# A change to a kernel

A Trainium2 kernel in raw Bass. Each change is traced through the code before it is run; then its result is given, and at the end why.

## The inputs

From the reference program:

~~~python
kernel_name = 'mk_conv_seq_d2_conv_nchw64_r2_2a6a9c'
~~~

The reference program's inputs, by name, type and shape:

~~~text
x: float32 [8, 32, 128, 128]
L0_conv_conv_w: float32 [72, 32]
L0_conv_bn_gamma: float32 [72]
L0_conv_bn_beta: float32 [72]
L0_conv_bn_mean: float32 [72]
L0_conv_bn_var: float32 [72]
L0_conv_lamb_l: float32 [32]
L0_conv_lamb_h: float32 [32]
L0_conv_inside_all: float32 [32, 1, 1]
L1_conv_w1: float32 [32, 32, 20, 20]
~~~

## The kernel

This version passes the check below. Parts that the changes do not touch are left out, as marked.

~~~python
from contextlib import ExitStack
import numpy as np
import concourse.bass as bass
from concourse import mybir
N, C, H = 8, 32, 128
MODES = 20
# ... lines 7 to 20 stand in the diff
NF = MODES + 1
TRIPLES = 11
BPAD = 32
# ... lines 24 to 47 stand in the diff
def column(s, b):
    return b if s == 0 else (MODES - b) % MODES
def gaussian():
    k = np.exp(-0.5 * np.arange(-REACH, REACH + 1, dtype=np.float32) ** 2)
    return (k / k.sum()).astype(np.float64)
def blur_matrix(n):
    k = gaussian()
    m = np.zeros((n, n))
# ... lines 56 to 59 left out
def constants():
    th = 2 * np.pi / H
    h = np.arange(H)
# ... lines 63 to 99 stand in the diff
                        for dj in (-1, 0, 1):
                            t = (di + 1) * 3 + dj + 1
                            k = g * ea ** di * eb ** dj
                            d[t, j, 0, s, q, b], d[t, j, 1, s, q, b] = k.real, k.imag
                            if di:
                                r = 0 if di < 0 else 2
# ... lines 106 to 112 stand in the diff
                        parts = [(r, ea ** di), (2 + r, -1j * ea ** di)]
                        if di:
                            parts.append((4 + (0 if di < 0 else 2) + r, 1 if di < 0 else ea))
                        for k, z in parts:
# ... lines 117 to 123 stand in the diff
        tw[0, 0, b], tw[0, 1, b] = np.cos(th * h * b), -np.sin(th * h * (b + 1))
        tw[1, 0, b], tw[1, 1, b] = -np.sin(th * h * b), -np.cos(th * h * (b + 1))
    rows = blur_matrix(H)
    tw = (tw.reshape(128, H) @ rows.T)[:, kept] * (0.5 / (H * H))
    tw[:, HALF] = 0
    lh = np.zeros((3, 128, H))
    for s in range(3):
        for a in range(MODES + 1):
# ... lines 132 to 141 stand in the diff
    wide[:, O_LH:O_TURN] = lh.transpose(1, 0, 2).reshape(128, -1)
    for s in range(S):
# ... lines 144 to 162 stand in the diff
    def view(ap, *dims):
        return bass.AP(tensor=ap.tensor, offset=ap.offset, ap=[ap.ap[0], *[list(d) for d in dims]])
    def from_(n, least):
        return not isinstance(n, int) or n >= least
    ctx = ExitStack()
    with ctx:
        def sb(name, shape):
            return ctx.enter_context(nc.sbuf_tensor(name, shape, fp32))
        def sem(name):
# ... lines 172 to 200 stand in the diff
        idle = sb("idle", [128, 256])
        mixin = sb("mixin", [128, Q * MODES, J, 3, N])
        mixed = sb("mixed", [Q * C, N, S * J, BPAD])
        modes = sb("modes", [128, 2, (C + 1) * NF + 1])
# ... lines 205 to 220 stand in the diff
            sem, ("zeroed", "mixin_dve", "mixin_act", "mix_done", "mixed_act", "mixed_dve"))
        gaps_zero, turned, modes_act, modes_dve, t_done, cols_act, cols_dve = map(
            sem, ("gaps_zero", "turned", "modes_act", "modes_dve", "t_done", "cols_act", "cols_dve"))
        f_done, rows_act, rows_dve = map(sem, ("f_done", "rows_act", "rows_dve"))
        out_first, out_done = sem("out_first"), [sem(f"out_done{i}") for i in range(2)]
# ... lines 226 to 232 stand in the diff
        CHUNKS = [(s, t, (6 if t == 0 else (5 if s < 2 else 4))) for t in (0, 6) for s in range(3)]
# ... lines 234 to 243 stand in the diff
            def load_images(n, u, lo, hi):
                return sp.dma_start(view(x_ring[:, u, lo * H:lo * H + 1], (H, hi - lo), (1, H)),
                                    by_row[n, :, lo:hi, :])
            def load(n, u, half):
                if from_(n, 2):
                    sp.wait_ge(s1_done, (n - 2) * NG1 + (half + 1) * NG1 // 2)
                load_images(n, u, half * HC, (half + 1) * HC).then_inc(x_in[2 * u + half], 16)
            sp.dma_start(k_wide[:, 0:O_BAS], wide[:, 0:O_BAS]).then_inc(consts_in, 16)
            load_images(0, 0, 0, G1).then_inc(x_first, 16)
            load_images(0, 0, G1, HC).then_inc(x_in[0], 16)
            load(0, 0, 1)
# ... lines 255 to 262 stand in the diff
                for half in range(2):
                    load(n, n % 2, half)
                if n < 4:
                    cut = slice((n - 2) * part, (n - 1) * part)
                    sp.dma_start(w_sb[:, cut, :], mix_w[:, cut, :]).then_inc(weights_in[n - 2], 16)
            def store(n, u, lo, hi, placed):
                sp.wait_ge(rows_act, n * ROUND + placed)
                sp.wait_ge(rows_dve, n * ROUND + placed)
                dst = out[bass.ds(n, 1), lo:hi, :, :]
                sp.dma_start(dst.rearrange("a c h w -> h (a c) w"), rows[:, u, lo:hi, :]
                             ).then_inc(out_done[u], 16)
            for s in range(3):
                sp.wait_ge(rows_dve if s == 1 else rows_act, PLACED[s])
                sp.dma_start(out[0, s:FIRST:3, :, :].rearrange("c h w -> h c w"), rows[:, 0, s:FIRST:3, :]
# ... lines 277 to 280 left out
            with sp.Fori(1, N // 2) as it:
                for u in range(2):
                    store(it * 2 + u, u, 0, FIRST, PLACED[1])
                    store(it * 2 + u, u, FIRST, C, ROUND)
            sp.wait_ge(out_first, 32)
            for u in range(2):
                sp.wait_ge(out_done[u], 32 * (N // 2))
        @block.tensor
        def _(pe):
# ... lines 290 to 383 stand in the diff
            pe.wait_ge(parts_done, N)
            keep_busy(8)
            for half in weights_in:
                pe.wait_ge(half, 16)
            pe.wait_ge(mixin_dve, 1)
            pe.wait_ge(mixin_act, 1)
            for b in range(MODES):
                for q in range(Q):
                    at = (b % 8) * 2 * J * N
                    for s in range(S):
                        last = nc.tensor.matmul(
                            view(ps[q * C:(q + 1) * C, B_MIX + b // 8, at:at + 1], (1, 2 * J * N)),
                            w_sb[:, (s * Q + q) * MODES + b, :],
                            mixin[:, q * MODES + b, :, 1 - s:3 - s, :], start=(s == 0), stop=(s == 1))
                if b % 8 == 7 or b == MODES - 1:
                    last.then_inc(mix_done, 1)
            def turn(n):
                if from_(n, 1):
                    pe.wait_ge(modes_act, n)
                    pe.wait_ge(modes_dve, n)
                for s in range(S):
                    for j in range(J):
# ... lines 406 to 409 left out
                        size = len(here) * C
                        for quad in range(4):
                            to = a + quad % 2
                            bank, slot = (0, to) if to < LOWER else (1, to - LOWER)
                            last = nc.tensor.matmul(
                                ps[32 * quad:32 * quad + 32, B_TURN + bank, slot * C:slot * C + size],
                                mixed[:, n, s * J + j, :],
                                k_wide[0:Q * C, O_TURN + (s * Q + first) * C:O_TURN + (s * Q + first) * C + size],
                                start=True, stop=True)
                last.then_inc(turned, 1)
# ... lines 420 to 425 left out
            def to_columns(n, u):
                for t in range(TRIPLES):
                    for half in (slice(0, 64), slice(64, 128)):
                        last = nc.tensor.matmul(ps[half, B_T + t // 6, (t % 6) * NW:(t % 6 + 1) * NW],
                                                modes[half, u, 3 * t * NF:3 * t * NF + 64],
                                                k_wide[half, O_TW:O_TW + NW], start=True, stop=True)
                    if t in (5, TRIPLES - 1):
                        last.then_inc(t_done, 1)
# ... lines 434 to 465 left out
        def place_modes(copy, bank, u):
            lo, size = (0, LOWER) if bank == 0 else (LOWER, NF - LOWER)
            return copy(view(modes[:, u, lo:lo + 1], (NF, C), (1, size)),
                        view(ps[:, B_TURN + bank, 0:1], (1, C), (C, size)))
        def place_rows(copy, k, u):
            s, t, nt = CHUNKS[k]
            return copy(view(rows[:, u, 3 * t + s, 0:1], (3 * H, nt), (H - HALF, 2), (1, HALF)),
                        view(ps[:, B_F[k % 3], 0:1], (NW, nt), (HALF, 2), (1, HALF)))
        def unmix(copy, bank):
            b0, nb = bank * 8, min(8, MODES - bank * 8)
            copy(view(mixed[:, 0, 0, b0:b0 + 1], (BPAD, J), (S * J * BPAD, N), (1, nb)),
                 view(ps[0:Q * C, B_MIX + bank, 0:1], (2 * N, J), (1, N), (2 * J * N, nb)))
            skip = 0
            if bank == 0:
                skip = 1
                copy(view(mixed[:, 0, J, 0:1], (BPAD, J), (S * J * BPAD, N)),
                     view(ps[0:Q * C, B_MIX, N:N + 1], (2 * N, J), (1, N)))
            first, at = MODES - b0 - skip, N + skip * 2 * J * N
            return copy(view(mixed[:, 0, J, first:first + 1], (BPAD, J), (S * J * BPAD, N), (-1, nb - skip)),
                        view(ps[0:Q * C, B_MIX + bank, at:at + 1], (2 * N, J), (1, N), (2 * J * N, nb - skip)))
        def place_parts(copy, j):
            part = slice(C * j, C * j + C)
            return copy(view(mixin[part, 0, j, 0, 0:1], (N, 2), (J * 3 * N, Q * MODES), (1, N)),
                        view(acc[part, 0, 0:1], (Q * MODES, 2), (1, Q * MODES), (PLANE, N)))
        def place_minus_odd(j):
            part = slice(C * j, C * j + C)
            return nc.scalar.mul(view(mixin[part, 0, j, 2, 0:1], (J * 3 * N, Q * MODES), (1, N)),
# ... lines 493 to 542 stand in the diff
                last = place_minus_odd(j)
            last.then_inc(mixin_act, 1)
            act.wait_ge(mix_done, 1)
            unmix(nc.scalar.copy, 0)
            act.wait_ge(mix_done, 3)
            unmix(nc.scalar.copy, 2).then_inc(mixed_act, 1)
            def modes_step(n, u):
                act.wait_ge(turned, n + 1)
                if from_(n, 2):
                    act.wait_ge(t_done, n * 2 - 2)
                place_modes(nc.scalar.copy, 0, u).then_inc(modes_act, 1)
            def cols_step(n, u):
                act.wait_ge(t_done, n * 2 + 1)
                nc.scalar.copy(cols[:, u, 0:6, :], ps[:, B_T, 0:6 * NW]).then_inc(cols_act, 1)
            def rows_step(n, u, it, chunks):
                if from_(it, 1) and chunks[0] < 3:
                    act.wait_ge(out_done[u], it * 32)
                for k in chunks:
                    act.wait_ge(f_done, n * 6 + k + 1)
                    place_rows(nc.scalar.copy, k, u).then_inc(
                        rows_act, PLACED[k] - (PLACED[k - 2] if k >= 2 else 0))
            def write_step(n, u, it):
                rows_step(n, u, it, (0, 2))
                cols_step(n + 1, 1 - u)
                modes_step(n + 2, u)
                rows_step(n, u, it, (4,))
# ... lines 569 to 574 left out
            with act.Fori(1, N // 2 - 1) as it:
                for u in range(2):
                    write_step(it * 2 + u, u, it)
            rows_step(N - 2, 0, N // 2 - 1, (0, 2))
            cols_step(N - 1, 1)
            rows_step(N - 2, 0, N // 2 - 1, (4,))
            rows_step(N - 1, 1, N // 2 - 1, (0, 2, 4))
        @block.vector
# ... lines 583 to 686 stand in the diff
                    acc[:, int(k), :], view(parts[:, 1, 0, 0:1], (1, PLANE)), float(share[k]), acc[:, int(k), :],
                    op0=ALU.mult, op1=ALU.add)
            last.then_inc(last_share, 1)
            dve.wait_ge(last_share, 1)
            dve.wait_ge(zeroed, 2)
# ... lines 692 to 698 stand in the diff
            last.then_inc(gaps_zero, 1)
            dve.wait_ge(mix_done, 2)
            unmix(nc.vector.tensor_copy, 1).then_inc(mixed_dve, 1)
            def modes_step(n, u):
                dve.wait_ge(turned, n + 1)
                if from_(n, 2):
                    dve.wait_ge(t_done, n * 2 - 2)
                place_modes(nc.vector.tensor_copy, 1, u).then_inc(modes_dve, 1)
            def cols_step(n, u):
                dve.wait_ge(t_done, n * 2 + 2)
                nc.vector.tensor_copy(cols[:, u, 6:TRIPLES, :],
                                      ps[:, B_T + 1, 0:(TRIPLES - 6) * NW]).then_inc(cols_dve, 1)
            def rows_step(n, u, it, chunks):
                if from_(it, 1) and chunks[0] < 3:
                    dve.wait_ge(out_done[u], it * 32)
# ... lines 714 to 717 left out
            def write_step(n, u, it):
                rows_step(n, u, it, (1,))
                cols_step(n + 1, 1 - u)
                modes_step(n + 2, u)
                rows_step(n, u, it, (3, 5))
# ... lines 723 to 728 left out
            with dve.Fori(1, N // 2 - 1) as it:
                for u in range(2):
                    write_step(it * 2 + u, u, it)
# ... lines 732 to 736 left out
        def _(pool):
            tt = nc.gpsimd.tensor_tensor
            nc.gpsimd.memset(mixin[:, :, :, :, :], 0.0)
            nc.gpsimd.memset(mixed[:, :, :, :], 0.0).then_inc(zeroed, 1)
            nc.gpsimd.memset(modes[:, :, :], 0.0)
            nc.gpsimd.memset(rows[:, :, :, :], 0.0).then_inc(zeroed, 1)
# ... lines 743 to 749 stand in the diff
                if not from_(n, 1):
                    tt(acc[:, :, :], src, weight, ALU.mult).then_inc(acc_done, 1)
                    return
                pool.wait_ge(acc_done, n)
                tt(spread[:, lo:, :], src, weight, ALU.mult).then_inc(spread_done, 1)
                pool.wait_ge(spread_done, n)
                tt(acc[:, lo:, :], acc[:, lo:, :], spread[:, lo:, :], ALU.add).then_inc(acc_done, 1)
            spread_step(0, 0)
            with pool.Fori(0, N // 2 - 2) as it:
                for m, u in ((it * 2 + 1, 1), (it * 2 + 2, 0)):
                    spread_step(m, u)
            spread_step(N - 3, 1)
            spread_step(N - 2, 0)
# ... lines 763 to 788 stand in the diff
    nc = bacc.Bacc("TRN2", target_bir_lowering=False, num_devices=1)
    args = [nc.dram_tensor(k, a.shape, mybir.dt.from_np(a.dtype), kind="ExternalInput").ap()
            for k, a in arrays.items()]
    out = nc.dram_tensor("out", (N, C, H, H), mybir.dt.float32, kind="ExternalOutput").ap()
    hartley_conv_kernel(nc, *args, out)
    result = run_bass_kernel_spmd(nc, [arrays], core_ids=[0])
    return result.results[0]["out"]
~~~

## The check

Each version is built for the chip and then run in the instruction-level simulator with its race detector on. The run must end, and the outputs must be finite and agree with the reference within bounds. A version can fail by a data race, a semaphore race, a deadlock, NaN or inf, wrong values, a read of memory that it has not written, or a refusal by the build. The simulator fills memory that was never written with NaN and refuses most reads of bytes that still belong to an earlier tile.

## Change 1, to the kernel above

~~~diff
--- before.py
+++ after.py
@@ -7,14 +7,17 @@
 GROUPS, TAPS = 8, 9
 J, Q, S = 4, 3, 2
 SQ = S * Q
-NP = SQ * 2 * J + 2 * J
-NU = 2 * MODES + 4
-NEDGE = 2 * (S * MODES + 1)
-NDATA = SQ * NU + 2 * NEDGE
+IDX = SQ + 2
+FN = 32
+YC = 2 * FN
 KT = TAPS + 1
-KROWS = KT * J
+KROWS = GROUPS * TAPS + 2
+KPAD = 80
 PLANE = SQ * MODES
-ND, NA, NB = 2 * PLANE, 3 * SQ * 8, 4 * PLANE
+NB1 = MODES + 1
+WIDE = SQ * NB1
+ND, NA, NB = 2 * WIDE, 3 * SQ * 8, 4 * WIDE
+NTAB = ND + NA + NB
 NTERM = 9
 HALF = 33
 NW = 2 * HALF
@@ -24,24 +27,17 @@
 REACH = 4
 LOWER = 12
 O_LT = 0
-O_ID = 64
-O_RU = O_ID + 128
-O_RE = O_RU + S * 2 * NU
-O_BAS = O_RE + NEDGE
-O_BT = O_BAS + 3 * PLANE
+O_RU = 64
+O_BAS = O_RU + 4 * FN
+O_BT = O_BAS + 3 * WIDE
 O_TW = O_BT + N * N
 O_LH = O_TW + NW
 O_TURN = O_LH + 3 * H
 NC128 = O_TURN + S * Q * C
-O_TAB = 0
-O_MA = ND + NA + NB
-O_MB, O_MC = O_MA + H, O_MA + 2 * H
-O_PICK = O_MA + 3 * H
-NC40 = O_PICK + GROUPS * TAPS
-P_L, P_H, P_IN = 0, C, 2 * C
-P_GAMMA = 3 * C
-P_BETA, P_MEAN, P_VAR = P_GAMMA + GROUPS, P_GAMMA + 2 * GROUPS, P_GAMMA + 3 * GROUPS
-NPAR = P_GAMMA + 4 * GROUPS
+P_A, P_B = 0, C
+P_ONE = 2 * C
+P_GAMMA, P_BETA, P_MEAN, P_VAR = (P_ONE + 1 + i for i in range(4))
+NPAR = P_VAR + 1
 def frequency(s, j, q):
     a = min(Q * j + q, MODES // 2)
     return a if s == 0 else (MODES - a) % MODES
@@ -63,37 +59,35 @@
     e1, e2 = np.zeros(H), np.zeros(H)
     e1[1], e1[H - 1] = 1, -1
     e2[H - 2], e2[0] = 1, -1
-    lt = np.zeros((H, NP))
-    ru = np.zeros((H, S, 2, NU))
-    re = np.zeros((H, NEDGE))
-    basis = np.zeros((3, S, Q, MODES))
-    for s in range(S):
-        for q in range(Q):
-            for j in range(J):
+    lt = np.zeros((H, 2, J, IDX))
+    basis = np.zeros((3, S, Q, NB1))
+    for j in range(J):
+        for s in range(S):
+            for q in range(Q):
                 a = frequency(s, j, q)
-                lt[:, ((s * Q + q) * 2) * J + j] = np.cos(th * a * h)
-                lt[:, ((s * Q + q) * 2 + 1) * J + j] = np.sin(th * a * h)
-        for b in range(MODES):
-            bb = column(s, b)
-            c, sn = np.cos(th * bb * h), np.sin(th * bb * h)
-            ru[:, s, 0, b], ru[:, s, 0, MODES + b] = c, sn
-            ru[:, s, 1, b], ru[:, s, 1, MODES + b] = -sn, c
-            re[:, s * MODES + b], re[:, NEDGE // 2 + s * MODES + b] = c, sn
-            basis[:, s, :, b] = np.array([1, np.cos(th * bb), np.sin(th * bb)])[:, None]
-        ru[:, s, 0, 2 * MODES], ru[:, s, 0, 2 * MODES + 1] = e1, e2
-        ru[:, s, 1, 2 * MODES + 2], ru[:, s, 1, 2 * MODES + 3] = e1, e2
-    lt[:, NP - 2 * J:NP - J], lt[:, NP - J:] = e1[:, None], e2[:, None]
-    re[:, NEDGE // 2 - 1], re[:, NEDGE - 1] = e1, e2
-    d = np.zeros((KT, J, 2, S, Q, MODES))
-    e = np.zeros((KT, J, 4, S, Q, MODES))
+                lt[:, 0, j, s * Q + q] = np.cos(th * a * h)
+                lt[:, 1, j, s * Q + q] = np.sin(th * a * h)
+        lt[:, 0, j, SQ], lt[:, 0, j, SQ + 1] = e1, e2
+    ru = np.zeros((2, 2, FN, H))
+    for b in range(NB1):
+        bb = b % MODES
+        c, sn = np.cos(th * bb * h), np.sin(th * bb * h)
+        ru[0, 0, b], ru[0, 1, b] = c, -sn
+        ru[1, 0, b], ru[1, 1, b] = sn, c
+        basis[:, :, :, b] = np.array([1, np.cos(th * bb), np.sin(th * bb)])[:, None, None]
+    ru[0, 0, NB1], ru[0, 0, NB1 + 1] = e1, e2
+    ru[0, 1, NB1 + 2], ru[0, 1, NB1 + 3] = e1, e2
+    ru = ru.reshape(2, 2, FN, 2, 2, FN).transpose(3, 1, 5, 0, 4, 2)
+    d = np.zeros((KT, J, 2, S, Q, NB1))
+    e = np.zeros((KT, J, 4, S, Q, NB1))
     f = np.zeros((KT, J, 3, S, Q, 8))
     for j in range(J):
         for s in range(S):
             for q in range(Q):
                 a = frequency(s, j, q)
                 ea = np.exp(1j * th * a)
-                for b in range(MODES):
-                    bb = column(s, b)
+                for b in range(NB1):
+                    bb = b % MODES
                     eb = np.exp(1j * th * bb)
                     g = 1 - 1j * np.conj(ea) * np.conj(eb)
                     for di in (-1, 0, 1):
@@ -106,7 +100,7 @@
                                 z = g * (1 if di < 0 else ea) * eb ** dj
                                 e[t, j, r, s, q, b], e[t, j, r + 1, s, q, b] = z.real, z.imag
                     if a == 0 and bb == 0:
-                        d[TAPS, j, 0, s, q, b] = 1
+                        d[TAPS, j, 0, s, q, b] = -1
                 for di in (-1, 0, 1):
                     for dj in (-1, 1):
                         t, r = (di + 1) * 3 + dj + 1, (0 if dj < 0 else 1)
@@ -117,7 +111,7 @@
                             m = ([z, -1j * z * np.conj(ea), -z * np.conj(ea)] if dj < 0
                                  else [-1j * np.conj(ea) * z, z, 1j * z])
                             f[t, j, :, s, q, k] = np.real(m)
-    table = np.concatenate([d.reshape(KROWS, ND), f.reshape(KROWS, NA), e.reshape(KROWS, NB)], 1)
+    taps = np.concatenate([d.reshape(KT, J, ND), f.reshape(KT, J, NA), e.reshape(KT, J, NB)], 2)
     kept = np.concatenate([np.arange(HALF), np.arange(H - HALF, H)])
     tw = np.zeros((2, 2, BPAD, H))
     for b in range(MODES):
@@ -132,10 +126,8 @@
             lh[s, s * NF + a] = rows @ np.cos(th * h * a)
             lh[s, 64 + s * NF + a] = rows @ np.sin(th * h * a)
     wide = np.zeros((128, NC128), np.float32)
-    wide[:, O_LT:O_LT + NP] = lt
-    wide[:, O_ID:O_RU] = np.eye(128)
-    wide[:, O_RU:O_RE] = ru.reshape(H, -1)
-    wide[:, O_RE:O_BAS] = re
+    wide[:, O_LT:O_RU] = lt.reshape(H, YC)
+    wide[:, O_RU:O_BAS] = ru.reshape(H, -1)
     wide[:, O_BAS:O_BT] = basis.reshape(1, -1)
     wide[:, O_BT:O_TW] = blur_matrix(N).T.reshape(1, -1)
     wide[:, O_TW:O_LH] = tw
@@ -144,19 +136,15 @@
         for q in range(Q):
             at = O_TURN + (s * Q + (q if s == 0 else Q - 1 - q)) * C
             wide[q * C:(q + 1) * C, at:at + C] = blur_matrix(C).T
-    t, own = np.arange(KROWS) // J, np.kron(np.arange(KROWS) % J, 1)[:, None] == (np.arange(128) // C)[None]
-    narrow = np.zeros((KROWS, NC40), np.float32)
-    narrow[:, O_TAB:O_MA] = table
-    narrow[:, O_MA:O_MB] = own * (t < TAPS)[:, None]
-    narrow[:, O_MB:O_MC] = own * (t == TAPS // 2)[:, None]
-    narrow[:, O_MC:O_PICK] = -1.0 * own * (t == TAPS)[:, None]
-    narrow[:, O_PICK:] = np.tile(t[:, None] == np.arange(TAPS)[None], (1, GROUPS))
-    return wide, narrow
-def hartley_conv_kernel(nc, x, wide, narrow, params, conv_wt, mix_w, out):
+    table = np.zeros((KPAD, J * NTAB), np.float32)
+    table[:KROWS] = taps.reshape(KT, -1)[[*range(TAPS)] * GROUPS + [TAPS, TAPS // 2]]
+    return wide, table
+def hartley_conv_kernel(nc, x, wide, taps_table, params, conv_wt, mix_w, out):
     fp32 = mybir.dt.float32
     ALU = mybir.AluOpType
     ACT = mybir.ActivationFunctionType
     AX = mybir.AxisListType
+    UNITS = 2
     HC = C // 2
     G1 = 8
     NG1 = C // G1
@@ -172,29 +160,19 @@
             return ctx.enter_context(nc.semaphore(name))
         x_ring = sb("x_ring", [H, 2, C * H])
         k_wide = sb("k_wide", [128, NC128])
-        k_narrow = sb("k_narrow", [KROWS, NC40])
-        par = sb("par", [KROWS, NPAR])
+        table = sb("table", [KPAD, J * NTAB])
+        par = sb("par", [KPAD, NPAR])
         conv_sb = sb("conv_sb", [C, GROUPS * TAPS])
         w_sb = sb("w_sb", [128, S * Q * MODES, C])
-        freq = sb("freq", [128, 2, G1 // 2 * H])
-        y_sb = sb("y_sb", [H, 2, NP, C])
-        data = sb("data", [128, 2, NDATA])
-        pooled = sb("pooled", [C, 1])
-        bn = sb("bn", [KROWS, 2, GROUPS])
-        gain = sb("gain", [KROWS, 3, C])
-        pick = sb("pick", [KROWS, GROUPS, TAPS])
-        kb_mul = sb("kb_mul", [KROWS, 128])
-        kb_add = sb("kb_add", [KROWS, 128])
-        kb_tmp = sb("kb_tmp", [KROWS, 128])
-        kb = sb("kb", [KROWS, 128])
-        lf_all = sb("lf_all", [KROWS, GROUPS * TAPS])
-        lf = sb("lf", [KROWS, GROUPS])
-        lf_bn = sb("lf_bn", [KROWS, GROUPS])
-        lf_tanh = sb("lf_tanh", [KROWS, GROUPS])
+        y_sb = sb("y_sb", [128, 2, C, 2, FN])
+        data = sb("data", [128, 2, IDX, 2, FN])
+        bn = sb("bn", [KPAD, 5])
+        tap_gain = sb("tap_gain", [KPAD, C])
+        tap_tanh = sb("tap_tanh", [KPAD, 2])
+        kb = sb("kb", [KPAD, 2, C])
         prod_a = sb("prod_a", [128, 3 * SQ, 8])
         coef_a = sb("coef_a", [128, 3 * SQ])
-        terms = sb("terms", [128, NTERM, PLANE])
-        xht = sb("xht", [128, PLANE])
+        terms = sb("terms", [128, NTERM, WIDE])
         parts = sb("parts", [128, 2, 2, Q * MODES])
         spread = sb("spread", [128, N, PLANE])
         acc = sb("acc", [128, N, PLANE])
@@ -205,16 +183,14 @@
         cols = sb("cols", [128, 2, TRIPLES, NW])
         rows = sb("rows", [H, 2, C, H])
         ps = ctx.enter_context(nc.psum_tensor("ps", [128, 8, 512], fp32))
-        consts_in, params_in, narrow_in, rest_in = map(
-            sem, ("consts_in", "params_in", "narrow_in", "rest_in"))
+        consts_in, params_in, table_in, rest_in = map(
+            sem, ("consts_in", "params_in", "table_in", "rest_in"))
         weights_in = [sem(f"weights_in{i}") for i in range(2)]
         x_in = [sem(f"x_in{i}") for i in range(4)]
         x_first, idle_ready = sem("x_first"), sem("idle_ready")
-        freq_out, turned_y = sem("freq_out"), sem("turned_y")
-        s1_done, y_out, s2_first, s2_done, pool_done, data_out = map(
-            sem, ("s1_done", "y_out", "s2_first", "s2_done", "pool_done", "data_out"))
-        setup, root_done, lf_done, k_step, bn_done, tanh_done, kb_done = map(
-            sem, ("setup", "root_done", "lf_done", "k_step", "bn_done", "tanh_done", "kb_done"))
+        s1_done, y_ready, s2_done, data_out = map(sem, ("s1_done", "y_ready", "s2_done", "data_out"))
+        setup, root_done, gains_done, lf_done, tanh_done, kb_done = map(
+            sem, ("setup", "root_done", "gains_done", "lf_done", "tanh_done", "kb_done"))
         coef_done, coef_used, f_step, parts_done, spread_done, acc_done, last_share = map(
             sem, ("coef_done", "coef_used", "f_step", "parts_done", "spread_done", "acc_done", "last_share"))
         zeroed, mixin_dve, mixin_act, mix_done, mixed_act, mixed_dve = map(
@@ -226,7 +202,7 @@
         B_DATA, B_LF, B_COEF = 4, 5, 6
         B_T, B_F = 3, (5, 6, 7)
         B_TURN, B_MIX = 1, 5
-        K_LINKS, F_LINKS = 3, 5
+        F_LINKS = 7
         def const(offset, *dims):
             return view(k_wide[:, offset:offset + 1], *dims)
         block = ctx.enter_context(nc.Block())
@@ -234,10 +210,6 @@
         FIRST = 18
         PLACED = (1, 3, 3, 4, 5, 5)
         ROUND = 5
-        def data_at(sq):
-            if sq == 0:
-                return ps[:, B_LF, GROUPS * TAPS:GROUPS * TAPS + NU]
-            return ps[:, B_DATA, sq * NU:(sq + 1) * NU]
         @block.sync
         def _(sp):
             by_row = x.rearrange("n c h w -> n h c w")
@@ -255,8 +227,8 @@
             load(1, 1, 0)
             sp.dma_start(par[:, :], params).then_inc(params_in, 16)
             sp.dma_start(conv_sb[:, :], conv_wt).then_inc(params_in, 16)
-            sp.dma_start(k_narrow[:, :], narrow).then_inc(narrow_in, 16)
             load(1, 1, 1)
+            sp.dma_start(table[:, :], taps_table).then_inc(table_in, 16)
             sp.dma_start(k_wide[:, O_BAS:], wide[:, O_BAS:]).then_inc(rest_in, 16)
             part = S * Q * MODES // 2
             for n in range(2, N):
@@ -290,94 +262,71 @@
             def keep_busy(count):
                 for _ in range(count):
                     nc.tensor.matmul(ps[:, 0, 0:256], idle[:, 0:128], idle[:, :], start=True, stop=True)
-            def stage1(n, it, u, g):
-                if isinstance(n, int) and n == 0 and g == 0:
+            def stage1(n, g):
+                u = n % 2
+                if n == 0 and g == 0:
                     pe.wait_ge(x_first, 16)
-                elif g % 2 == 0 or (isinstance(n, int) and n == 0):
-                    pe.wait_ge(x_in[2 * u + g // 2], it * 16 + 16)
-                if from_(n, 1) or g >= 2:
-                    pe.wait_ge(freq_out, n * NG1 + g - 1)
-                for half in range(2):
-                    at = (g * G1 + half * G1 // 2) * H
-                    last = nc.tensor.matmul(ps[half * 64:half * 64 + 64, g % 2, :], const(O_LT, (1, 64)),
-                                            x_ring[:, u, at:at + G1 // 2 * H], start=True, stop=True)
+                elif g % 2 == 0 or n == 0:
+                    pe.wait_ge(x_in[2 * u + g // 2], n // 2 * 16 + 16)
+                if n and g % 2 == 0:
+                    pe.wait_ge(y_ready, (n - 1) * UNITS + g // 2 + 1)
+                for side in range(2):
+                    at = g * G1 * H + side * 64
+                    last = nc.tensor.matmul(ps[side * 64:side * 64 + 64, g, :], const(O_LT, (1, YC)),
+                                            view(x_ring[:, u, at:at + 1], (H, G1), (1, 64)),
+                                            start=True, stop=True)
                 last.then_inc(s1_done, 1)
-            def turn_group(n, u, g):
-                pe.wait_ge(freq_out, n * NG1 + g + 1)
-                if from_(n, 1) or g >= 2:
-                    pe.wait_ge(y_out, n * NG1 + g - 1)
-                for i in range(G1 // 2):
-                    last = nc.tensor.transpose(ps[:, 2 + g % 2, i * 128:(i + 1) * 128],
-                                               freq[:, g % 2, i * H:(i + 1) * H], const(O_ID, (1, 128)))
-                last.then_inc(turned_y, 1)
-            def coefficients(m):
-                pe.wait_ge(kb_done, m + 1)
-                if from_(m, 1):
-                    pe.wait_ge(coef_used, m)
-                nc.tensor.matmul(ps[:, B_COEF, 0:ND + NA], kb[:, :], k_narrow[:, 0:ND + NA], start=True, stop=True)
-                nc.tensor.matmul(ps[:, B_COEF + 1, 0:NB], kb[:, :], k_narrow[:, ND + NA:O_MA],
-                                 start=True, stop=True).then_inc(coef_done, 1)
-            def stage2(n, u, quarter):
-                if quarter == 0:
-                    pe.wait_ge(y_out, (n + 1) * NG1)
-                    if from_(n, 1):
-                        pe.wait_ge(data_out, n)
-                if quarter < 3:
-                    for sq in (2 * quarter, 2 * quarter + 1):
-                        for cs in range(2):
-                            last = nc.tensor.matmul(data_at(sq),
-                                                    y_sb[:, u, (sq * 2 + cs) * J:(sq * 2 + cs + 1) * J, :],
-                                                    const(O_RU + ((sq // Q) * 2 + cs) * NU, (1, NU)),
-                                                    start=(cs == 0), stop=(cs == 1))
-                        if sq == 0:
-                            last.then_inc(s2_first, 1)
+            def stage2(n):
+                pe.wait_ge(y_ready, (n + 1) * UNITS)
+                if n:
+                    pe.wait_ge(data_out, n)
+                for part in range(2):
+                    for side in range(2):
+                        for j in range(J):
+                            last = nc.tensor.matmul(
+                                ps[32 * j:32 * j + 32, B_DATA, part * C * IDX:(part + 1) * C * IDX],
+                                const(O_RU + (part * 2 + side) * FN, (1, FN)),
+                                view(y_sb[:, n % 2, 0, side, j * IDX:j * IDX + 1], (YC, C), (1, IDX)),
+                                start=(side == 0), stop=(side == 1))
+                last.then_inc(s2_done, 1)
+            def filter_logits(n):
+                if n == 0:
+                    pe.wait_ge(params_in, 32)
                 else:
-                    for r in range(2):
-                        at = SQ * NU + r * NEDGE
-                        last = nc.tensor.matmul(ps[:, B_DATA, at:at + NEDGE],
-                                                y_sb[:, u, NP - 2 * J + r * J:NP - J + r * J, :],
-                                                const(O_RE, (1, NEDGE)), start=True, stop=True)
-                    last.then_inc(s2_done, 1)
-            def filter_logits(n):
-                if not from_(n, 1):
-                    pe.wait_ge(params_in, 32)
-                pe.wait_ge(pool_done, n + 1)
-                if from_(n, 1):
-                    pe.wait_ge(k_step, (n - 1) * K_LINKS + 1)
-                nc.tensor.matmul(ps[0:KROWS, B_LF, 0:GROUPS * TAPS], view(pooled[:, 0:1], (0, KROWS)),
-                                 conv_sb[:, :], start=True, stop=True).then_inc(lf_done, 1)
-            def load_step(n, it, u):
-                stage1(n, it, u, 0)
-                stage2(n - 1, 1 - u, 0)
-                stage1(n, it, u, 1)
-                turn_group(n, u, 0)
-                stage2(n - 1, 1 - u, 1)
-                filter_logits(n - 1)
-                stage1(n, it, u, 2)
-                turn_group(n, u, 1)
-                stage2(n - 1, 1 - u, 2)
-                stage1(n, it, u, 3)
-                turn_group(n, u, 2)
-                stage2(n - 1, 1 - u, 3)
-                coefficients(n - 1)
-                turn_group(n, u, 3)
+                    pe.wait_ge(tanh_done, n)
+                pe.wait_ge(data_out, n + 1)
+                nc.tensor.matmul(ps[0:GROUPS * TAPS, B_LF, 0:1], conv_sb[:, :], data[0:C, n % 2, 0, 0, 0:1],
+                                 start=True, stop=True).then_inc(lf_done, 1)
+            def coefficients(n):
+                if n == 0:
+                    pe.wait_ge(table_in, 16)
+                else:
+                    pe.wait_ge(coef_used, n)
+                pe.wait_ge(kb_done, n + 1)
+                for bank, lo, size in ((0, 0, ND + NA), (1, ND + NA, NB)):
+                    for j in range(J):
+                        at = j * NTAB + lo
+                        last = nc.tensor.matmul(ps[32 * j:32 * j + 32, B_COEF + bank, 0:size],
+                                                kb[0:KROWS, n % 2, :], table[0:KROWS, at:at + size],
+                                                start=True, stop=True)
+                last.then_inc(coef_done, 1)
             pe.wait_ge(idle_ready, 1)
             keep_busy(3)
             pe.wait_ge(consts_in, 16)
-            for g in range(NG1 + 1):
-                if g < NG1:
-                    stage1(0, 0, 0, g)
-                if g > 0:
-                    turn_group(0, 0, g - 1)
-            load_step(1, 0, 1)
-            with pe.Fori(1, N // 2) as it:
-                for u in range(2):
-                    load_step(it * 2 + u, it, u)
+            for g in range(NG1):
+                stage1(0, g)
+            for n in range(1, N):
+                stage1(n, 0)
+                stage1(n, 1)
+                stage2(n - 1)
+                stage1(n, 2)
+                filter_logits(n - 1)
+                stage1(n, 3)
+                coefficients(n - 1)
+            stage2(N - 1)
             keep_busy(2)
-            stage2(N - 1, 1, 0)
             filter_logits(N - 1)
-            for quarter in (1, 2, 3):
-                stage2(N - 1, 1, quarter)
+            keep_busy(2)
             coefficients(N - 1)
             keep_busy(8)
             pe.wait_ge(rest_in, 16)
@@ -493,50 +442,22 @@
                                  view(acc[part, 0, 0:1], (1, Q * MODES), (PLANE, N)), -1.0)
         @block.scalar
         def _(act):
-            def keep_freq(n, g):
-                act.wait_ge(s1_done, n * NG1 + g + 1)
-                nc.scalar.copy(freq[:, g % 2, :], ps[:, g % 2, :]).then_inc(freq_out, 1)
-            def keep_y(n, u, g):
-                act.wait_ge(turned_y, n * NG1 + g + 1)
-                nc.scalar.copy(view(y_sb[:, u, 0, g * G1:g * G1 + 1], (1, G1 // 2), (G1 // 2, 2), (C, NP)),
-                               view(ps[:, 2 + g % 2, 0:1], (128, G1 // 2), (64, 2), (1, NP))).then_inc(y_out, 1)
-            def keep_sums(m, u):
-                act.wait_ge(s2_first, m + 1)
-                nc.scalar.copy(data[:, u, 0:NU], data_at(0))
-                nc.scalar.mul(pooled[:, :], ps[0:C, B_LF, GROUPS * TAPS:GROUPS * TAPS + 1], 1.0 / (H * H)
-                              ).then_inc(pool_done, 1)
-            def tanh(m):
-                act.wait_ge(bn_done, m + 1)
-                nc.scalar.activation(lf_tanh[:, :], lf_bn[:, :], ACT.Tanh).then_inc(tanh_done, 1)
-            def keep_data(m, u):
-                act.wait_ge(s2_done, m + 1)
-                nc.scalar.copy(data[:, u, NU:], ps[:, B_DATA, NU:NDATA]).then_inc(data_out, 1)
-            def load_step(n, u):
-                keep_freq(n, 0)
-                keep_sums(n - 1, 1 - u)
-                keep_freq(n, 1)
-                keep_y(n, u, 0)
-                keep_freq(n, 2)
-                tanh(n - 1)
-                keep_y(n, u, 1)
-                keep_freq(n, 3)
-                keep_y(n, u, 2)
-                keep_data(n - 1, 1 - u)
-                keep_y(n, u, 3)
-            for g in range(NG1 + 1):
-                if g < NG1:
-                    keep_freq(0, g)
-                if g > 0:
-                    keep_y(0, 0, g - 1)
-            act.wait_ge(setup, 1)
-            nc.scalar.activation(bn[:, 0, :], bn[:, 1, :], ACT.Sqrt).then_inc(root_done, 1)
-            load_step(1, 1)
-            with act.Fori(1, N // 2) as it:
-                for u in range(2):
-                    load_step(it * 2 + u, u)
-            keep_sums(N - 1, 1)
-            tanh(N - 1)
-            keep_data(N - 1, 1)
+            def taps(n):
+                act.wait_ge(lf_done, n + 1)
+                if n == 0:
+                    act.wait_ge(gains_done, 2)
+                nc.scalar.activation(tap_tanh[0:GROUPS * TAPS, n % 2:n % 2 + 1], ps[0:GROUPS * TAPS, B_LF, 0:1],
+                                     ACT.Tanh, bias=bn[0:GROUPS * TAPS, 4:5], scale=bn[0:GROUPS * TAPS, 3:4]
+                                     ).then_inc(tanh_done, 1)
+                act.wait_ge(tanh_done, n + 1)
+                if n >= 2:
+                    act.wait_ge(coef_done, n - 1)
+                nc.scalar.activation(kb[0:KROWS, n % 2, :], tap_gain[0:KROWS, :], ACT.Copy,
+                                     scale=tap_tanh[0:KROWS, n % 2:n % 2 + 1]).then_inc(kb_done, 1)
+            act.wait_ge(setup, 2)
+            nc.scalar.activation(bn[:, 1:2], bn[:, 0:1], ACT.Sqrt).then_inc(root_done, 1)
+            for n in range(N):
+                taps(n)
             act.wait_ge(last_share, 1)
             act.wait_ge(zeroed, 2)
             for j in range(J):
@@ -583,104 +504,106 @@
         def _(dve):
             tt, tr = nc.vector.tensor_tensor, nc.vector.tensor_reduce
             nc.vector.memset(idle[:, :], 0.5).then_inc(idle_ready, 1)
-            dve.wait_ge(params_in, 32)
-            dve.wait_ge(narrow_in, 16)
-            par_g = [par[:, o:o + GROUPS] for o in (P_GAMMA, P_BETA, P_MEAN, P_VAR)]
-            nc.vector.tensor_scalar(bn[:, 1, :], par_g[3], 1e-5, None, ALU.add).then_inc(setup, 1)
-            nc.vector.scalar_tensor_tensor(gain[:, 0, :], par[:, P_IN:P_IN + C], 1.0, par[:, P_L:P_L + C],
-                                           op0=ALU.add, op1=ALU.mult)
-            tt(gain[:, 1, :], par[:, P_IN:P_IN + C], par[:, P_L:P_L + C], ALU.mult)
-            nc.vector.tensor_scalar(gain[:, 2, :], par[:, P_H:P_H + C], 1.0, None, ALU.add).then_inc(setup, 1)
-            dve.wait_ge(root_done, 1)
-            nc.vector.reciprocal(lf[:, :], bn[:, 0, :]).then_inc(setup, 1)
-            dve.wait_ge(setup, 3)
-            def gains(i):
-                return view(gain[:, i, 0:1], (0, J), (1, C))
-            tt(bn[:, 0, :], par_g[0], lf[:, :], ALU.mult).then_inc(setup, 1)
-            tt(view(kb_mul[:, 0:1], (C, J), (1, C)), gains(0),
-               view(k_narrow[:, O_MA:O_MA + 1], (C, J), (1, C)), ALU.mult)
-            tt(view(kb_add[:, 0:1], (C, J), (1, C)), gains(1),
-               view(k_narrow[:, O_MC:O_MC + 1], (C, J), (1, C)), ALU.mult)
-            tt(view(kb_tmp[:, 0:1], (C, J), (1, C)), gains(2),
-               view(k_narrow[:, O_MB:O_MB + 1], (C, J), (1, C)), ALU.mult).then_inc(setup, 1)
-            dve.wait_ge(setup, 5)
-            tt(kb_add[:, :], kb_add[:, :], kb_tmp[:, :], ALU.add)
-            tt(pick[:, :, :], view(bn[:, 0, 0:1], (1, GROUPS), (0, TAPS)),
-               view(k_narrow[:, O_PICK:O_PICK + 1], (TAPS, GROUPS), (1, TAPS)), ALU.mult)
-            tt(lf_bn[:, :], par_g[2], bn[:, 0, :], ALU.mult).then_inc(setup, 1)
-            dve.wait_ge(setup, 6)
-            tt(bn[:, 1, :], par_g[1], lf_bn[:, :], ALU.subtract).then_inc(setup, 1)
-            dve.wait_ge(setup, 7)
-            def taps(n):
-                base = n * K_LINKS
-                dve.wait_ge(lf_done, n + 1)
-                tt(lf_all[:, :], ps[0:KROWS, B_LF, 0:GROUPS * TAPS],
-                   view(pick[:, 0, 0:1], (1, GROUPS * TAPS)), ALU.mult).then_inc(k_step, 1)
-                dve.wait_ge(k_step, base + 1)
-                tr(lf[:, :], view(lf_all[:, 0:1], (TAPS, GROUPS), (1, TAPS)), AX.X, ALU.add).then_inc(k_step, 1)
-                dve.wait_ge(k_step, base + 2)
-                tt(lf_bn[:, :], lf[:, :], bn[:, 1, :], ALU.add).then_inc(bn_done, 1)
-                dve.wait_ge(tanh_done, n + 1)
-                tt(view(kb_tmp[:, 0:1], (C, J), (J, GROUPS), (1, C // GROUPS)),
-                   view(lf_tanh[:, 0:1], (0, J), (1, GROUPS), (0, C // GROUPS)),
-                   view(kb_mul[:, 0:1], (C, J), (J, GROUPS), (1, C // GROUPS)), ALU.mult).then_inc(k_step, 1)
-                dve.wait_ge(k_step, base + 3)
-                tt(kb[:, :], kb_tmp[:, :], kb_add[:, :], ALU.add).then_inc(kb_done, 1)
-            def combine_products(m, u):
-                entry = lambda at, *dims: view(data[:, u, at:at + 1], *dims)
+            def prepare():
+                col = lambda at: par[:, at:at + 1]
+                nc.vector.memset(tap_tanh[:, :], 1.0).then_inc(setup, 1)
+                dve.wait_ge(params_in, 32)
+                nc.vector.tensor_scalar(bn[:, 0:1], col(P_VAR), 1e-5, None, ALU.add).then_inc(setup, 1)
+                nc.vector.scalar_tensor_tensor(tap_gain[:, :], par[:, P_A:P_A + C], col(P_ONE), par[:, P_B:P_B + C],
+                                               op0=ALU.add, op1=ALU.mult).then_inc(gains_done, 1)
+                dve.wait_ge(root_done, 1)
+                nc.vector.reciprocal(bn[:, 2:3], bn[:, 1:2]).then_inc(setup, 1)
+                dve.wait_ge(setup, 3)
+                tt(bn[:, 0:1], col(P_GAMMA), bn[:, 2:3], ALU.mult).then_inc(setup, 1)
+                dve.wait_ge(setup, 4)
+                tt(bn[:, 1:2], col(P_MEAN), bn[:, 0:1], ALU.mult).then_inc(setup, 1)
+                nc.vector.tensor_scalar(bn[:, 3:4], bn[:, 0:1], 1.0 / (H * H), None, ALU.mult)
+                dve.wait_ge(setup, 5)
+                tt(bn[:, 4:5], col(P_BETA), bn[:, 1:2], ALU.subtract).then_inc(gains_done, 1)
+            def turn_y(n, unit):
+                dve.wait_ge(s1_done, n * NG1 + 2 * unit + 2)
+                if n >= 2 and unit == 0:
+                    dve.wait_ge(s2_done, n - 1)
+                half = C // 2
+                nc.vector.transpose(
+                    view(y_sb[:, n % 2, unit * half, 0, 0:1], (1, half * YC)),
+                    view(ps[:, 2 * unit, 0:1], (1, half * YC))).then_inc(y_ready, 1)
+            def turn_data(n):
+                dve.wait_ge(s2_done, n + 1)
+                if n >= 2:
+                    dve.wait_ge(lf_done, n - 1)
+                nc.vector.transpose(
+                    view(data[:, n % 2, 0, 0, 0:1], (FN, 2), (2 * FN, IDX), (1, FN)),
+                    view(ps[:, B_DATA, 0:1], (C * IDX, 2), (1, IDX), (IDX, C))).then_inc(data_out, 1)
+            def combine_products(m):
+                entry = lambda i, part, f, *dims: view(data[:, m % 2, i, part, f:f + 1], *dims)
                 low = lambda at, *dims: view(ps[:, B_COEF, at:at + 1], *dims)
-                edge = SQ * NU
                 dve.wait_ge(coef_done, m + 1)
                 dve.wait_ge(data_out, m + 1)
-                tt(view(prod_a[:, 0, 0:1], (8 * SQ, 3), (8, SQ), (1, 4)), entry(2 * MODES, (0, 3), (NU, SQ), (1, 4)),
+                tt(view(prod_a[:, 0, 0:1], (8 * SQ, 3), (8, SQ), (1, 4)), entry(0, 0, NB1, (0, 3), (2 * FN, SQ), (1, 4)),
                    low(ND, (8 * SQ, 3), (8, SQ), (1, 4)), ALU.mult)
-                tt(view(prod_a[:, 0, 4:5], (8, 3 * SQ), (1, 4)),
-                   entry(edge + NEDGE // 2 - 1, (0, 3 * SQ), (NEDGE // 2, 4)),
-                   low(ND + 4, (8, 3 * SQ), (1, 4)), ALU.mult).then_inc(f_step, 1)
-                tt(view(terms[:, 0, 0:1], (MODES, SQ), (PLANE, 2), (1, MODES)),
-                   entry(0, (NU, SQ), (MODES, 2), (1, MODES)),
-                   low(0, (MODES, SQ), (PLANE, 2), (1, MODES)), ALU.mult)
-                for s in range(S):
-                    at = s * Q * MODES
-                    last = tt(view(terms[:, 2, at:at + 1], (PLANE, 4), (MODES, Q), (1, MODES)),
-                              entry(edge + s * MODES, (NEDGE // 2, 4), (0, Q), (1, MODES)),
-                              view(ps[:, B_COEF + 1, at:at + 1], (PLANE, 4), (MODES, Q), (1, MODES)), ALU.mult)
-                last.then_inc(coef_used, 1)
-            def combine_sum(m, u):
+                tt(view(prod_a[:, 0, 4:5], (8, 3 * SQ), (2, 2), (1, 2)),
+                   entry(SQ, 0, NB1, (0, 3 * SQ), (2 * FN, 2), (1, 2)),
+                   low(ND + 4, (8, 3 * SQ), (2, 2), (1, 2)), ALU.mult).then_inc(f_step, 1)
+                if m:
+                    dve.wait_ge(parts_done, m)
+                tt(view(terms[:, 0, 0:1], (NB1, SQ), (WIDE, 2), (1, NB1)),
+                   entry(0, 0, 0, (2 * FN, SQ), (FN, 2), (1, NB1)),
+                   low(0, (NB1, SQ), (WIDE, 2), (1, NB1)), ALU.mult)
+                tt(view(terms[:, 2, 0:1], (WIDE, 4), (NB1, SQ), (1, NB1)),
+                   entry(SQ, 0, 0, (FN, 4), (0, SQ), (1, NB1)),
+                   view(ps[:, B_COEF + 1, 0:1], (WIDE, 4), (NB1, SQ), (1, NB1)), ALU.mult).then_inc(coef_used, 1)
+            def combine_edges(m):
                 base = m * F_LINKS
                 dve.wait_ge(f_step, base + 1)
                 tr(coef_a[:, :], prod_a[:, :, :], AX.X, ALU.add).then_inc(f_step, 1)
                 dve.wait_ge(f_step, base + 2)
-                tt(view(terms[:, 6, 0:1], (MODES, 3 * SQ), (1, MODES)), view(coef_a[:, 0:1], (1, 3 * SQ), (0, MODES)),
-                   const(O_BAS, (MODES, 3 * SQ), (1, MODES)), ALU.mult).then_inc(f_step, 1)
+                tt(view(terms[:, 6, 0:1], (NB1, 3 * SQ), (1, NB1)), view(coef_a[:, 0:1], (1, 3 * SQ), (0, NB1)),
+                   const(O_BAS, (NB1, 3 * SQ), (1, NB1)), ALU.mult).then_inc(f_step, 1)
+            def combine_sum(m):
+                base = m * F_LINKS
+                flat = lambda plane, count: view(terms[:, plane, 0:1], (1, count * WIDE))
+                dve.wait_ge(coef_used, m + 1)
                 dve.wait_ge(f_step, base + 3)
-                dve.wait_ge(coef_used, m + 1)
-                tr(xht[:, :], view(terms[:, 0, 0:1], (1, PLANE), (PLANE, NTERM)), AX.X, ALU.add).then_inc(f_step, 1)
+                tt(flat(0, 4), flat(0, 4), flat(4, 4), ALU.add).then_inc(f_step, 1)
                 dve.wait_ge(f_step, base + 4)
-                if from_(m, 2):
+                tt(flat(0, 2), flat(0, 2), flat(2, 2), ALU.add).then_inc(f_step, 1)
+                dve.wait_ge(f_step, base + 5)
+                tt(flat(0, 1), flat(0, 1), flat(1, 1), ALU.add).then_inc(f_step, 1)
+                dve.wait_ge(f_step, base + 6)
+                tt(flat(0, 1), flat(0, 1), flat(8, 1), ALU.add).then_inc(f_step, 1)
+                dve.wait_ge(f_step, base + 7)
+                if m >= 2:
                     dve.wait_ge(acc_done, m - 1)
-                half = Q * MODES
-                tt(parts[:, u, 0, :], xht[:, 0:half], xht[:, half:], ALU.subtract).then_inc(f_step, 1)
-                tt(parts[:, u, 1, :], xht[:, 0:half], xht[:, half:], ALU.add).then_inc(parts_done, 1)
-            def load_step(m, u):
-                combine_products(m, u)
-                combine_sum(m, u)
-                taps(m + 1)
-            dve.wait_ge(rest_in, 16)
-            taps(0)
-            for m in range(2):
-                load_step(m, m)
-            with dve.Fori(1, N // 2 - 1) as it:
-                for u in range(2):
-                    load_step(it * 2 + u, u)
-            combine_products(N - 2, 0)
-            taps(N - 1)
-            combine_sum(N - 2, 0)
-            combine_products(N - 1, 1)
-            combine_sum(N - 1, 1)
+                low = view(terms[:, 0, 0:1], (NB1, Q), (1, MODES))
+                high = view(terms[:, 0, Q * NB1 + MODES:Q * NB1 + MODES + 1], (NB1, Q), (-1, MODES))
+                for part, op in ((0, ALU.subtract), (1, ALU.add)):
+                    last = tt(view(parts[:, m % 2, part, 0:1], (MODES, Q), (1, MODES)), low, high, op)
+                last.then_inc(parts_done, 1)
+            turn_y(0, 0)
+            turn_y(0, 1)
+            prepare()
+            for n in range(1, N):
+                if n >= 2:
+                    combine_products(n - 2)
+                turn_y(n, 0)
+                if n == 2:
+                    dve.wait_ge(rest_in, 16)
+                if n >= 2:
+                    combine_edges(n - 2)
+                turn_data(n - 1)
+                if n >= 2:
+                    combine_sum(n - 2)
+                turn_y(n, 1)
+            combine_products(N - 2)
+            turn_data(N - 1)
+            combine_edges(N - 2)
+            combine_sum(N - 2)
+            combine_products(N - 1)
+            combine_edges(N - 1)
+            combine_sum(N - 1)
             dve.wait_ge(acc_done, N - 1)
             dve.wait_ge(parts_done, N)
-            dve.wait_ge(f_step, N * F_LINKS)
             share = blur_matrix(N)[:, N - 1]
             for k in np.flatnonzero(share):
                 last = nc.vector.scalar_tensor_tensor(
@@ -692,7 +615,6 @@
             for j in range(J):
                 last = place_parts(nc.vector.tensor_copy, j)
             last.then_inc(mixin_dve, 1)
-            dve.wait_ge(y_out, N * NG1)
             for quad in range(4):
                 bank, slot = (1, NF - 1 - LOWER) if quad % 2 == 0 else (0, 0)
                 last = nc.vector.memset(ps[32 * quad:32 * quad + 32, B_TURN + bank, slot * C:slot * C + C], 0.0)
@@ -743,7 +665,6 @@
             pool.wait_ge(rest_in, 16)
             def spread_step(n, u):
                 pool.wait_ge(parts_done, n + 1)
-                pool.wait_ge(f_step, (n + 1) * F_LINKS)
                 lo = max(n - REACH, 0) if isinstance(n, int) else 0
                 src = view(parts[:, u, 0, 0:1], (0, N - lo), (1, PLANE))
                 weight = view(k_wide[:, bass.ds(n * N + (O_BT + lo), 1)], (1, N - lo), (0, PLANE))
@@ -763,26 +684,32 @@
 def kernel(**inputs):
     import concourse.bacc as bacc
     from concourse.bass_utils import run_bass_kernel_spmd
-    wide, narrow = constants()
+    wide, table = constants()
     w1 = np.asarray(inputs["L1_conv_w1"])
     a_at = np.array([[[frequency(s, j, q) for q in range(Q)] for s in range(S)] for j in range(J)])
     b_at = np.array([[column(s, b) for b in range(MODES)] for s in range(S)])
     mix_w = w1[:, :, a_at[:, :, :, None], b_at[None, :, None, :]]
     mix_w = mix_w.transpose(2, 0, 3, 4, 5, 1).reshape(J * C, S * Q * MODES, C)
     mix_w = np.ascontiguousarray(mix_w)
-    def per_channel(a):
-        return np.broadcast_to(np.asarray(a).reshape(1, C), (KROWS, C))
-    def per_tap(a):
-        a = np.asarray(a).reshape(GROUPS, TAPS).T
-        return np.repeat(np.concatenate([a, a[:1]], 0), J, axis=0)
-    params = np.concatenate(
-        [per_channel(inputs[f"L0_conv_{k}"]) for k in ("lamb_l", "lamb_h", "inside_all")]
-        + [per_tap(inputs[f"L0_conv_bn_{k}"]) for k in ("gamma", "beta", "mean", "var")], 1)
+    given = {k: np.asarray(inputs[f"L0_conv_{k}"]).reshape(-1) for k in (
+        "lamb_l", "lamb_h", "inside_all", "bn_gamma", "bn_beta", "bn_mean", "bn_var")}
+    params = np.zeros((KPAD, NPAR), np.float32)
+    for g in range(GROUPS):
+        at, own = slice(g * TAPS, (g + 1) * TAPS), slice(g * C // GROUPS, (g + 1) * C // GROUPS)
+        params[at, P_A:P_A + C][:, own] = given["inside_all"][own]
+        params[at, P_B:P_B + C][:, own] = given["lamb_l"][own]
+    params[KROWS - 2, P_A:P_A + C], params[KROWS - 2, P_B:P_B + C] = given["inside_all"], given["lamb_l"]
+    params[KROWS - 1, P_A:P_A + C], params[KROWS - 1, P_B:P_B + C] = given["lamb_h"], 1
+    params[:, P_ONE] = 1
+    params[KROWS - 2, P_ONE] = 0
+    params[:, P_VAR] = 1
+    for at, k in ((P_GAMMA, "bn_gamma"), (P_BETA, "bn_beta"), (P_MEAN, "bn_mean"), (P_VAR, "bn_var")):
+        params[0:GROUPS * TAPS, at] = given[k]
     arrays = {
         "x": np.ascontiguousarray(inputs["x"]),
         "wide": wide,
-        "narrow": narrow,
-        "params": np.ascontiguousarray(params),
+        "taps_table": table,
+        "params": params,
         "conv_wt": np.ascontiguousarray(np.asarray(inputs["L0_conv_conv_w"]).T),
         "mix_w": mix_w,
     }
~~~

### Trace

1. The hunks in order.
   - Constants: IDX=8, FN=32, YC=64, KROWS=74, KPAD=80, NB1=21, WIDE=126, ND=252, NA=144, NB=504, NTAB=900, new O_ offsets, F_LINKS=7.
   - Host tables: lt, ru, d/e/f, a -1 at tap row TAPS, and a table of 80 x 3600.
   - Buffers: y_sb, data, bn, tap_gain, tap_tanh, kb and terms replace freq, pooled, gain, pick, xht and others.
   - Semaphores: y_ready, gains_done and table_in are new. freq_out, y_out, turned_y, pool_done, k_step, bn_done, s2_first and narrow_in go.
   - PE: stage1 writes banks 0-3, stage2 bank 4, filter_logits bank 5, coefficients banks 6 and 7.
   - ACT: taps replaces the copies. DVE: prepare, turn_y, turn_data, combine_*. Pool: the wait on f_step goes. Host: params.

2. Bank sizes. Stage 1 writes `ps[side*64:side*64+64, g, :]`, moving operand (H,8),(1,64) = 512 columns. Stage 2 part p writes 256 columns at p*256, so bank 4 is exactly full. Coefficients: 252+144=396 and 504 columns, both within 512. SBUF per partition: x_ring 32768, k_wide (64+128+378+64+66+384+192=1276)*4=5104, table 14400, w_sb 120*32*4=15360, y_sb 2*32*64*4=16384, data 4096, terms 4536, spread 3840, acc 3840, mixed 8*8*32*4=8192, modes 2*694*4=5552, mixin 60*4*3*8*4=23040, rows 32768, cols 5808. These and the small ones come to about 180 KB, well below 208 KiB.

3. Stage 1 layout. Partition side*64+f, column image channel c*64 + w'. turn_y transposes 32x32 blocks over 1024 columns (two banks): `view(y_sb[..., unit*half,0,0:1], (1, half*YC))`, half=16, 16*64=1024. Each block at columns 32k has its 32 partitions (f within quadrant) become columns: y_sb[32*quad + w'', c, block-half, f]. Quad 0,1 hold side 0, f 0..31 (j=0,1) and 32..63. lt columns are (2, J, IDX): f = cs*32 + j*8 + idx. So quad = side*2+cs; partition w''; the third dim is the column block, 32 of w. Width is w = side*64 + colblock*32 + w''.

4. ru check: ru is (cs, part, FN, H); reshape H to (2,2,32) gives axes (cs, part, fn, A, B, w''). transpose(3,1,5,0,4,2) would index the 6 axes of `ru.reshape(2, 2, FN, 2, 2, FN)`: (A, part?, ...). Axis 0 cs, 1 part, 2 fn, 3 A, 4 B, 5 w''. Result is (A, part, w'', cs, B, fn), and the partition should be (A, cs, w'') with free (part, B, fn). Is the second axis cs or part?

5. The initialisation decides it: `ru[0, 0, b], ru[0, 1, b] = c, -sn` and `ru[1,0,b], ru[1,1,b] = sn, c`. In the old code, ru[:, s, 0, b]=c, ru[:, s, 0, MODES+b]=sn, and for index 1 (sine rows) -sn and c. So old cs=0 gives (part0 c, part1 sn) and cs=1 gives (-sn, c). New: ru[0,0]=c, ru[0,1]=-sn, ru[1,0]=sn, ru[1,1]=c, so the first axis is part and the second is cs. The result (A, cs, w'', part, B, fn) is right. Edges: old cs=0 held e1,e2 at 2*MODES and cs=1 held them at +2,+3. New ru[0,0,21..22] and ru[0,1,23..24]: part 0, consistent. The correction to step 4 is that axis 0 is part.

6. Stage 2 stationary: const(O_RU+(part*2+side)*32), K=128, M=32; moving (YC,C),(1,IDX) at j*8, 256 columns, output partitions 32j, columns c*8+idx. The lt row for idx SQ is e1,e2 only in cs 0, and lt is zero in cs 1. With e1 as row, part 0 gives c, part 1 gives sn, matching re. `start` side 0, stop side 1: groups at different j are different quadrants, and part 0 finishes before part 1 starts. Part 1's first matmul clears bits only, not data. Each closed.

7. turn_data: PSUM bank 4, quadrant j partition fn, columns part*256+c*8+idx. Input view order (part, idx, c): 16 blocks of 32 channels. Output (FN,2),(64,8),(1,32): data[32j+c, idx, part, fn]. Matches `entry(i, part, f)`. All 128 partitions are written. A transpose with a strided fp32 PSUM input in 32-column blocks: the Trainium skill places VectorE transposes at 32x32 blocks and permits PSUM reads of any dtype; nothing forbids a 3-D pattern.

8. Filter logits: stationary conv_sb[32, 72], moving data[0:32, n%2, 0,0,0:1]: idx 0, part 0, frequency 0, j=0: the sum over the image, frequency a=0,b=0. The 1/(H*H) moved into bn[:,3]. Output 72 partitions, one column: g*9+t order, as conv_wt was ordered g*TAPS+t. Tanh with scale bn[:,3]=gain/H², bias bn[:,4]=beta-mean*gain. par[0:72] given[k] in the same order (the old per_tap reshaped GROUPS,TAPS). Good.

9. Gains: tap_gain=(A+ONE)*B: row g*9+t: (inside+1)*lamb_l over own channels. Old grouping: kb_tmp view (C,J),(J,GROUPS),(1,C//GROUPS), C//GROUPS=4 consecutive. own=slice(4g,4g+4), same. Row 72: inside*lamb_l with ONE=0, d=-1 replaces O_MC's -1. Row 73: (lamb_h+1)*1, table row TAPS//2. The old own-mask for kb_add at TAPS//2 used gains(2). The list `[*range(9)]*8+[9,4]` matches. tap_tanh rows 72-79 are 1.0. Non-own params 0 with B=0 give 0. P_VAR=1 is the default in rows 72-79.

10. setup order. memset, inc 1; after params, tensor_scalar, inc 2. ACT waits setup 2, Sqrt writes bn[:,1]; DVE reciprocal bn[:,2] inc 3; bn[:,0] inc 4; bn[:,1] at wait 4 inc 5; bn[:,3] reads bn[:,0] after wait 4; wait 5 then bn[:,4], gains_done 2. Is bn[:,3] complete before gains_done 2? The DVE completes in order, and gains_done=2 comes from a later instruction on that strict FIFO. tap_gain gives gains_done 1. ACT rows 0:72 of tap_tanh overwrite memset, after setup 2.

11. PE waits for reuse. stage1(n,0): y_ready (n-1)*2+1, stage1(n,2): (n-1)*2+2: banks 0,1 by unit 0, banks 2,3 by unit 1. turn_y(n,0) waits s1_done n*4+2, unit 1 n*4+4. keep_busy writes bank 0 with idle: after n=0..7 stage 2 waited y_ready 16, so bank 0 is free. Initial keep_busy and stage1 are same engine. y_sb slot reuse: n>=2 unit 0 waits s2_done n-1; image n-2's stage2 is done. Both slots' unit 1 follow on DVE.

12. Bank 4: stage2(n) waits data_out n; data slot n%2 reuse at turn_data(n): waits lf_done n-1 for PE's read of image n-2; DVE reads are older, in combine_products(n-2), and combine_sum(n-2) has waited for coef_used n-1 before turn_data(n). At turn_data(n-1), combine_products(n-2) is already issued, n-3 complete. At the tail turn_data(N-1) after combine_products(N-2); image N-3 earlier. Fine. Bank 5: filter_logits waits tanh_done n. tanh_done is incremented once per taps. lf: ACT reads bank 5 only.

13. Banks 6/7: coefficients waits coef_used n, set by the last product of combine_products(n-1); the f_step op reading bank 6 is earlier on DVE. kb slot: ACT waits coef_done n-1 before writing. tap_tanh column n%2: image n-2's Copy is earlier on ACT, a WAR, and the wait for tanh_done n in taps(n-1) covers it.

14. Deadlock. n=1: PE stage1(1,0) waits y_ready 1; stage1(1,1); stage2(0) waits y_ready 2; filter_logits(0) waits data_out 1. DVE: turn_y(0,*), prepare (params, root_done by ACT), turn_y(1,0), turn_data(0), turn_y(1,1) waits s1_done 8, from stage1(1,3), after filter. coefficients(0) waits kb_done. n=2: DVE combine_products(0) waits coef_done 1: PE reaches it without DVE. turn_y(2,0) needs stage1(2,1), whose y_ready 3 exists; slot wait s2_done 1. The tail: combine_products(6), turn_data(7) needs stage2(7), y_ready 16; given. coefficients(7) wants coef_used 7, given before. ACT parallel. DMA: load(n) waits s1_done (n-2)*4+2 or 4; the x_in counts n//2*16+16 fit.

15. x_in race? x_in[0] for image 0 comes from the second piece, 16; x_first covers g 0. For image 0 g=1, wait x_in[0] 16. Good. table_in, rest_in: combine_edges at n==2 after the wait. Pool waits rest_in too.

16. combine_products: prod_a WAR: previous tr earlier on DVE, and combine_edges waits for its f_step increment (base + 2). `dve.wait_ge(parts_done, m)` guards terms. terms planes 0,1 from low(0): d; plane 2-5 e; 6-8 basis. (0..3)+=(4..7), (0,1)+=(2,3), 0+=1, 0+=8: 9 planes all. flat(0,4)+flat(4,4) in place at identical addresses. f_step: 1 products, 2 coef_a, 3 edges, 4-7 sums: 7 per image. But in the loop combine_products(m+1) is issued only after combine_sum(m); at the tail too. Counts hold.

17. s=1 in parts. old: column(1,b)=(20-b)%20; new table stores b 0..20 with high view starting at index 20 stepping -1: b=0 gives 20 → 0, b=1 gives 19. Correct. Start offset Q*NB1+MODES=83, (21,3),(-1,20): lowest 83-19=64 ≥ 63. `bb = b % MODES`; a==0 and bb==0 sets both. f for column independent of b; basis extends. data for f index 0..20: ru covers NB1 with wrap; edges at 21..24. f view: entry(0,0,21,...,(1,4)) = e1(cs0), e2(cs0), e1(cs1), e2(cs1) as before. prod_a 4..7: entry(SQ,0,21,(0,18),(64,2),(1,2)): order e1row-e1col, e1row-e2col, e2row-e1col, e2row-e2col. Old order: NEDGE//2 step over re e1, re e2 for row e1, then row e2; same. e planes: (FN,4) = idx6 part0, idx6 part1, idx7 part0, part1; old r*NEDGE + c/sn, same.

18. Old data s dimension: ru with s used column(s,b); frequency(s) in lt retained. Good.

19. Engine legality. Four-operand-dim views: entry with partition plus 3 dims; low 3 dims. At most one input is PSUM in each tensor_tensor. In two-SBUF ops all start at partition 0. Transposes FP32 32x32: output count 1024 x 128 partitions; block structure from flat (1,1024) view crosses two PSUM banks in one read, which the Trainium skill allows on trn2. The ACT writes kb[0:74] from SBUF with scale pointer at partition 0, legal. Copy with scale pointer and no bias: legal in the ACTIVATE form func(scale*in+bias).

20. Dropped waits. Pool's `f_step` wait: parts part 0 then part 1, only the second increments parts_done; DVE completes in order, so parts_done covers both. parts slot reuse: acc_done m-1 for m>=2. dve's final `y_out` wait before memset of banks 1,2: those banks are last written by stage 1 and last read by turn_y on DVE itself; but keep_busy writes bank 0 only. Bank 1 memset needs PE's stage1 done: turn_y waited s1_done. `mix` writes banks 5..7: PE waits parts_done N, after all coefs are read; bank 5's ACT read precedes kb. B_T=3, 4 later, read by turn_y/turn_data, which precede parts_done. Final dve read of parts: parts_done N waited. Closed. The mixin place_minus_odd on ACT after taps; nothing shared.

21. Is memory unwritten anywhere? tap_gain all 80; kb rows 0:74; data all; table DMA whole. mixin and rest unchanged. lt[:, 1, j, SQ] zero. conv_sb stationary K=32, moving data[0:32]: partition base equal, 0.

22. Forecast: no step ended in a fault. The riskiest new access is the DVE transpose from PSUM with permuted 3-D pattern in turn_data; the line `view(data[:, n % 2, 0, 0, 0:1], (FN, 2), (2 * FN, IDX), (1, FN))` matches its sixteen blocks to the input's. The builder's treatment of that pattern is the remaining doubt. A pass is expected.

Verdict before the run: it passes the check (chance of passing: 77 in 100).

### Result

The version passed the check. It also gave the right result on a Trainium2 chip.

## Why change 1 passed

A near version failed with a data race:

~~~text
RaceCondition: Single-core race (core 0)
READ(terms) without proper synchronization with prior op WRITE(terms) which is DVE instruction #21, but this READ is only synchronized with DVE instructions through #20.
Prior Instruction I-1458 : DVE TensorTensor wait:S[f_step]>=2 out=[dt.float32@terms_set+756:[[1134, 128], [1, 378]]] in=[dt.float32@coef_a_set:[[18, 128], [1, 18], [0, 21]], dt.float32@k_wide_set+192:[[1276, 128], [1, 378]]] op=AluOpType.mult  update:S[f_step]++1
[cut]
~~~

From that version to this one:

~~~diff
--- before.py
+++ after.py
@@ -546,4 +546,6 @@
                    entry(SQ, 0, NB1, (0, 3 * SQ), (2 * FN, 2), (1, 2)),
                    low(ND + 4, (8, 3 * SQ), (2, 2), (1, 2)), ALU.mult).then_inc(f_step, 1)
+                if m:
+                    dve.wait_ge(parts_done, m)
                 tt(view(terms[:, 0, 0:1], (NB1, SQ), (WIDE, 2), (1, NB1)),
                    entry(0, 0, 0, (2 * FN, SQ), (FN, 2), (1, NB1)),
@@ -563,4 +565,5 @@
                 flat = lambda plane, count: view(terms[:, plane, 0:1], (1, count * WIDE))
                 dve.wait_ge(coef_used, m + 1)
+                dve.wait_ge(f_step, base + 3)
                 tt(flat(0, 4), flat(0, 4), flat(4, 4), ALU.add).then_inc(f_step, 1)
                 dve.wait_ge(f_step, base + 4)
~~~

The easiest place to break is `terms` inside one DVE queue. `combine_edges` writes planes 6 to 8 (3 x 126 = 378 elements) and increments `f_step` to base + 3. `combine_sum` then reads planes 4 to 7 through `flat(4, 4)`. `dve.wait_ge(coef_used, m + 1)` covers only planes 0 to 5. `dve.wait_ge(f_step, base + 3)` covers the rest.

The near version lacks that line. Its message names the writer: `terms_set+756`, which is 6 x 126 and so plane 6, 378 elements long, after `wait:S[f_step]>=2`. The unsynchronised read is likely the first `tt(flat(0, 4), flat(0, 4), flat(4, 4), ALU.add)`; the message cuts off before naming it.

The deciding rule is in the Trainium skill's VectorE page: the pipeline drain between instructions does not make a same-engine read-after-write safe, and a semaphore does. The message applies the same rule.

The other added line, `dve.wait_ge(parts_done, m)`, keeps the next image's products from overwriting plane 0 while the two `parts` operations still read it. No shown message tests that line alone. The near version on a chip: not run.

The trace in hindsight. The forecast was right. Step 16 came nearest: it quoted the `parts_done` guard and numbered `f_step` 1 to 7 with 7 per image, which recounts correctly. It did not quote `dve.wait_ge(f_step, base + 3)` or ask what orders planes 6 to 8 before the first sum. Step 22 named the transpose in `turn_data` as riskiest instead.

Step 3, "f 0..31 (j=0,1)", is false: with f = cs*32 + j*8 + idx, f 0..31 is cs 0 with all four j. Step 4, "axes (cs, part, fn, A, B, w'')", is false: the first axis is part and the second cs, as step 5 corrects.

The result settles the doubt in step 22 about the builder accepting the permuted 3-D PSUM transpose.

To carry over. When a reduction on VectorE is replaced by a chain of adds over planes written by several earlier VectorE instructions, check that the waits before the first add cover every writer of the planes it reads, because queue order alone does not cover the read.
